# A change to a kernel

A Trainium2 kernel in Tile for eight cores. Each change is traced through the code before it is run; then its result is given, and at the end why.

## The inputs

From the reference program:

~~~python
kernel_name = 'mk_xattn_ffn_d1_seqx_r4_da2e3f'
~~~

The reference program's inputs, by name, type and shape, before any split over the cores:

~~~text
x: bfloat16 [4, 512, 256]
ctx_1024: bfloat16 [4, 512, 256]
L0_xattn_Wq: bfloat16 [256, 256]
L0_xattn_bq: bfloat16 [256]
L0_xattn_Wk: bfloat16 [256, 256]
L0_xattn_bk: bfloat16 [256]
L0_xattn_Wv: bfloat16 [256, 256]
L0_xattn_bv: bfloat16 [256]
L0_xattn_Wg: bfloat16 [256, 256]
L0_xattn_bg: bfloat16 [256]
L0_xattn_Wo: bfloat16 [256, 256]
L0_xattn_bo: bfloat16 [256]
L0_ffn_gate_w: bfloat16 [256, 8]
L0_ffn_base_wgu: bfloat16 [256, 1408]
L0_ffn_base_wd: bfloat16 [704, 256]
L0_ffn_exp_wgu: bfloat16 [8, 256, 1408]
L0_ffn_exp_wd: bfloat16 [8, 704, 256]
~~~

## The kernel

This version passes the check below.

~~~python
import numpy as np
import ml_dtypes
import concourse.bass as bass
import concourse.tile as tile
from concourse import mybir
from concourse.libnrt import (
    PhysicalAddress,
    get_dma_mask_from_physical,
    logical_to_physical_core_id,
)
F32 = mybir.dt.float32
BF = mybir.dt.bfloat16
U32 = mybir.dt.uint32
I32 = mybir.dt.int32
ACTF = mybir.ActivationFunctionType
ALU = mybir.AluOpType
AX = mybir.AxisListType
P = 128
E = 256
HD = 16
I = 704
NE = 8
NJ = 6
C = 128
FLAG_AT = 4
NM = 11
def input_shard_spec():
    return {
        "x": (("core_a", "core_b"), "hbm", None),
        "ctx_1024": (("core_a", "core_b"), None, None),
    }
def _consts():
    c = np.zeros((P, 4 * P), np.float32)
    c[:, 0:P] = np.eye(P)
    c[:, P:2 * P] = np.triu(np.ones((P, P)), 1)
    c[:, 2 * P:3 * P] = 1.0
    c[:, 3 * P:4 * P] = np.arange(1, P + 1)[None, :]
    return c.astype(ml_dtypes.bfloat16)
def kernel(tc: tile.TileContext, ins: dict, outs: list) -> None:
    nc = tc.nc
    out = outs[0]
    x_in = ins["x"]
    ctx_in = ins["ctx_1024"]
    Wq, Wk, Wv = ins["L0_xattn_Wq"], ins["L0_xattn_Wk"], ins["L0_xattn_Wv"]
    Wg, Wo = ins["L0_xattn_Wg"], ins["L0_xattn_Wo"]
    bq, bk, bv = ins["L0_xattn_bq"], ins["L0_xattn_bk"], ins["L0_xattn_bv"]
    bg, bo = ins["L0_xattn_bg"], ins["L0_xattn_bo"]
    gate_w = ins["L0_ffn_gate_w"]
    bwgu, bwd = ins["L0_ffn_base_wgu"], ins["L0_ffn_base_wd"]
    ewgu, ewd = ins["L0_ffn_exp_wgu"], ins["L0_ffn_exp_wd"]
    cdram = nc.inline_tensor(_consts(), name="kconsts")
    ET = mybir.EngineType
    with tc.sbuf_pool(name="keep", bufs=1) as keep, tc.sbuf_pool(name="work", bufs=2) as work, \
            tc.psum_pool(name="ps", bufs=1) as ps, \
            tc.manual_schedule(engines={ET.PE, ET.Activation, ET.DVE, ET.Pool, ET.SP}):
        def bank(b, shape, dt, name):
            return ps.tile(shape, dt, name=name, offset=2048 * b)
        kept = {}
        def kt(shape, dt, name):
            if name not in kept:
                kept[name] = keep.tile(shape, dt, name=name)
            return kept[name]
        cst = keep.tile([P, 4 * P], BF, name="cst")
        ident = cst[:, 0:P]
        utri = cst[:, P:2 * P]
        ones = cst[:, 2 * P:3 * P]
        iota1 = cst[:, 3 * P:4 * P]
        one1 = cst[0:1, 2 * P:2 * P + 1]
        xs = keep.tile([P, 2, E], BF, name="xs")
        cown = keep.tile([P, 2, E], BF, name="cown")
        coth = keep.tile([P, E], BF, name="coth")
        wq = keep.tile([P, 2, E], BF, name="wq")
        wk = keep.tile([P, 2, E], BF, name="wk")
        wqp = keep.tile([P, 2, 2 * E], BF, name="wqp")
        wkp = keep.tile([P, 2, 2 * E], BF, name="wkp")
        wv = keep.tile([P, 2, E], BF, name="wv")
        wg = keep.tile([P, 2, E], BF, name="wg")
        wo = keep.tile([P, 2, E + 16], BF, name="wo")
        brow = keep.tile([1, 1, E], BF, name="brow")
        bgrow = keep.tile([1, 3 * P], BF, name="bgrow")
        borow = keep.tile([1, E + 16], BF, name="borow")
        bpad = keep.tile([8, P], BF, name="bpad")
        bcol = keep.tile([P, 8], F32, name="bcol")
        gw = keep.tile([P, 2, NE], BF, name="gw")
        vv = keep.tile([P, 4, 8, HD + 1], BF, name="vv")
        warm = keep.tile([P, 512], BF, name="warm")
        mhalf = keep.tile([P, 2], F32, name="mhalf")
        dum = keep.tile([P, 2], F32, name="dum")
        pid = nc.sync.partition_id()
        half = pid % 2
        xv = x_in.rearrange("b (p t) f -> p (b t) f", t=2)
        cv = ctx_in.rearrange("b (h p t) f -> h p (b t) f", h=2, t=2)
        def w_view(w):
            return w.rearrange("(k p) f -> p k f", p=P)
        nc.scalar.dma_start(out=xs[:], in_=xv)
        nc.scalar.dma_start(out=cst[:], in_=cdram[:, :])
        nc.scalar.dma_start(out=wk[:], in_=w_view(Wk))
        nc.sync.dma_start(out=cown[:], in_=cv[bass.ds(half, 1)].rearrange("h p t f -> p (h t) f"))
        nc.sync.dma_start(out=coth[:], in_=cv[bass.ds(1 - half, 1), :, 1, :].rearrange("h p f -> p (h f)"))
        nc.sync.dma_start(out=wq[:], in_=w_view(Wq))
        nc.sync.dma_start(out=wv[:], in_=w_view(Wv))
        nc.sync.dma_start(out=wg[:], in_=w_view(Wg))
        nc.sync.dma_start(out=wo[:, :, 0:E], in_=w_view(Wo))
        nc.sync.dma_start(out=gw[:], in_=w_view(gate_w))
        nc.vector.memset(bpad[:], 0.0)
        nc.vector.memset(bpad[0:4, :].rearrange("g (i d) -> g i d", d=32)[:, :, HD:HD + 2], 1.0)
        nc.vector.memset(warm[:], 0.0)
        nc.vector.memset(dum[:], 0.0)
        nc.vector.memset(mhalf[:], -0.5)
        nc.vector.memset(wkp[:], 0.0)
        nc.vector.memset(wqp[:], 0.0)
        nc.vector.memset(vv[:, :, :, HD:HD + 1], 2.0)
        for i, b in enumerate((bk, bq)):
            nc.gpsimd.dma_start(out=bpad[4 * i:4 * i + 4, :].rearrange("g (i d) -> g i d", d=32)[:, :, 0:HD], in_=b.rearrange("(g i d) -> g i d", g=4, d=HD))
        nc.gpsimd.dma_start(out=brow[0:1, 0, :], in_=bv.rearrange("(o f) -> o f", o=1))
        nc.gpsimd.dma_start(out=bgrow[0:1, P:], in_=bg.rearrange("(o f) -> o f", o=1))
        nc.gpsimd.dma_start(out=borow[0:1, 0:E], in_=bo.rearrange("(o f) -> o f", o=1))
        nc.scalar.activation(out=dum[:, 1:2], in_=dum[:, 0:1], func=ACTF.Exp)
        wdh = keep.tile([P, NE + 1, E], BF, name="wdh")
        wgu_t, wd_t = [], []
        for e in range(NE + 1):
            wt = keep.tile([P, 2, 2 * I], BF, name=f"wgu{e}")
            dt_ = keep.tile([P, 5, E], BF, name=f"wd{e}")
            srcg = bwgu if e == 0 else ewgu[e - 1]
            srcd = bwd if e == 0 else ewd[e - 1]
            nc.sync.dma_start(out=wt[:], in_=w_view(srcg))
            if e == 0:
                nc.sync.dma_start(out=wdh[64:128, 0, :], in_=bwd[0:64, :])
            nc.sync.dma_start(out=dt_[:], in_=srcd[64:704, :].rearrange("(j p) f -> p j f", p=P))
            if e == 0:
                nc.sync.dma_start(out=wdh[64:128, 1:, :], in_=ewd[:, 0:64, :].rearrange("e p f -> p e f"))
            wgu_t.append(wt)
            wd_t.append(dt_)
        xrT = keep.tile([P, 2, 2 * P], BF, name="xrT")
        xT = keep.tile([P, 2, 2 * P], BF, name="xT")
        cT = keep.tile([P, 2, 3 * P], BF, name="cT")
        qT = keep.tile([P, 4, 2 * P], BF, name="qT")
        kT = keep.tile([P, 4, 2 * P], BF, name="kT")
        xn = keep.tile([P, 2, E], BF, name="xn")
        gt = keep.tile([P, 3, P], F32, name="gt")
        x1 = [keep.tile([P, E], F32, name=f"x1_{t}") for t in range(2)]
        x2 = [keep.tile([P, E], BF, name=f"x2_{t}") for t in range(2)]
        x2T = [keep.tile([P, 2, P], BF, name=f"x2T_{t}") for t in range(2)]
        gx = keep.tile([P, 2, 16], BF, name="gx")
        def warmup(n, b=7):
            pw_ = bank(b, [P, 512], F32, "pwarm")
            for _ in range(n):
                nc.tensor.matmul(out=pw_[:], lhsT=warm[:, 0:P], rhs=warm[:], start=True, stop=True)
        warmup(5)
        def normalise(dst, src, mv, rs):
            nc.vector.tensor_scalar(
                out=dst, in0=src, scalar1=mv[:, 0:1], scalar2=rs[:, 0:1], op0=ALU.subtract, op1=ALU.mult)
        lna = []
        sta = keep.tile([P, 2, 6], F32, name="sta")
        mva = keep.tile([P, 2, 2], F32, name="mva")
        vea = keep.tile([P, 2], F32, name="vea")
        rsa = [keep.tile([P, 1], F32, name=f"rsa{t}") for t in range(2)]
        for t in range(2):
            nc.vector.bn_stats(out=sta[:, t, :], in_=xs[:, t, :])
        for t in range(2):
            nc.vector.bn_aggr(out=mva[:, t, :], in_=sta[:, t, :])
        for t in range(2):
            nc.vector.tensor_scalar(out=vea[:, t:t + 1], in0=mva[:, t, 1:2], scalar1=1e-5, scalar2=None, op0=ALU.add)
            nc.gpsimd.tensor_tensor(out=rsa[t][:], in0=vea[:, t:t + 1], in1=mhalf[:, 0:1], op=ALU.pow)
        nc.gpsimd.tensor_copy(out=bgrow[0:1, 0:P], in_=bgrow[0:1, P:2 * P])
        hbuf = [keep.tile([P, 6, P], BF, name=f"h{i}") for i in range(5)]
        nc.gpsimd.memset(wdh[0:64, :, :], 0.0)
        for hb in hbuf:
            nc.gpsimd.memset(hb[0:64, 0, :], 0.0)
        def pad_heads(dst, src):
            nc.vector.tensor_copy(out=dst.rearrange("p k (h d) -> p (k h) d", d=32)[:, :, 0:HD], in_=src.rearrange("p k (h d) -> p (k h) d", d=HD))
        pad_heads(wkp[:], wk[:])
        tpr = bank(6, [P, 2, 2, P], BF, "tpr")
        for k in range(2):
            for t in range(2):
                nc.tensor.transpose(out=tpr[:, k, t, :], in_=xs[:, t, k * P:(k + 1) * P], identity=ident)
        nc.scalar.copy(out=xrT[:].rearrange("p k f -> p (k f)"), in_=tpr[:].rearrange("p k t q -> p (k t q)"))
        tpbias = bank(3, [P, 8], BF, "tpbias")
        nc.tensor.transpose(out=tpbias[:], in_=bpad[:], identity=ident[0:8, 0:8])
        nc.vector.tensor_copy(out=bcol[:], in_=tpbias[:])
        tpc0 = bank(5, [P, 2, 2 * P], BF, "tpc0")
        for k in range(2):
            for t in range(2):
                nc.tensor.transpose(out=tpc0[:, k, t * P:(t + 1) * P], in_=cown[:, t, k * P:(k + 1) * P], identity=ident)
        nc.scalar.copy(out=cT[:, :, 0:2 * P], in_=tpc0[:])
        tpc1 = bank(4, [P, 2, P], BF, "tpc1")
        for k in range(2):
            nc.tensor.transpose(out=tpc1[:, k, :], in_=coth[:, k * P:(k + 1) * P], identity=ident)
        warmup(1)
        for t in range(2):
            normalise(xn[:, t, :], xs[:, t, :], mva[:, t, :], rsa[t])
            if t == 0:
                pad_heads(wqp[:], wq[:])
        tpx = bank(1, [P, 2, 2, P], BF, "tpx")
        for t in range(2):
            for k in range(2):
                nc.tensor.transpose(out=tpx[:, k, t, :], in_=xn[:, t, k * P:(k + 1) * P], identity=ident)
        nc.vector.tensor_copy(out=xT[:].rearrange("p k f -> p (k f)"), in_=tpx[:].rearrange("p k t q -> p (k t q)"))
        def k_proj(pk, gs):
            for n, g in enumerate(gs):
                c0 = 0 if g < 2 else P
                for k in range(2):
                    nc.tensor.matmul(out=pk[:, n, :], lhsT=wkp[:, k, g * P:(g + 1) * P], rhs=cT[:, k, c0:c0 + 2 * P], start=(k == 0), stop=(k == 1))
        def q_proj(pq, gs, t):
            for n, g in enumerate(gs):
                for k in range(2):
                    nc.tensor.matmul(out=pq[:, n, :], lhsT=wqp[:, k, g * P:(g + 1) * P], rhs=xT[:, k, t * P:(t + 1) * P], start=(k == 0), stop=(k == 1))
        pk0 = [bank(3 * g, [P, 1, 2 * P], F32, f"pk0_{g}") for g in range(2)]
        for g in range(2):
            k_proj(pk0[g], (g,))
        nc.scalar.activation(out=kT[:, 0, :], in_=pk0[0][:, 0, :], func=ACTF.Identity, bias=bcol[:, 0:1])
        nc.vector.tensor_scalar(out=kT[:, 1, :], in0=pk0[1][:, 0, :], scalar1=bcol[:, 1:2], scalar2=None, op0=ALU.add)
        nc.scalar.copy(out=cT[:, :, 2 * P:], in_=tpc1[:])
        pq0 = bank(2, [P, 2, P], F32, "pq0")
        q_proj(pq0, (0, 1), 0)
        nc.vector.tensor_tensor(out=qT[:, 0:2, 0:P], in0=pq0[:], in1=bcol[:, 4:6].unsqueeze(2).to_broadcast([P, 2, P]), op=ALU.add)
        pq1 = bank(6, [P, 4, P], F32, "pq1")
        q_proj(pq1, (0, 1, 2, 3), 1)
        nc.vector.tensor_tensor(out=qT[:, :, P:], in0=pq1[:], in1=bcol[:, 4:8].unsqueeze(2).to_broadcast([P, 4, P]), op=ALU.add)
        units = [(0, 0), (1, 0), (1, 1)]
        sst, pts, pos = {}, {}, {}
        def scores(u, c, nr=HD):
            qt, gg = units[u]
            ss = bank(2 * c, [P, 2, 2, 2, P], F32, "ss")
            pT = work.tile([P, 2, 2, 2, P], BF, name="pT", tag="pT", bufs=3)
            for kk in range(2):
                for hp in range(2):
                    for i in range(2):
                        r = 32 * (2 * c + i)
                        g = 2 * gg + hp
                        nc.tensor.matmul(
                            out=ss[:, i, hp, kk, :], lhsT=kT[r:r + nr, g, kk * P:(kk + 1) * P],
                            rhs=qT[r:r + nr, g, qt * P:(qt + 1) * P], start=True, stop=True, tile_position=(r, 0))
            nc.scalar.activation(out=pT[:], in_=ss[:], func=ACTF.Exp, scale=float(HD) ** -0.5)
            pts[u, c] = pT
        def pv(u, c):
            qt, gg = units[u]
            if c == 0:
                pos[u] = bank((5, 4, 5)[u], [P, 8, HD + 1], F32, "po")
            for i in range(2):
                for hp in range(2):
                    h = 4 * hp + 2 * c + i
                    for kk in range(2):
                        nc.tensor.matmul(
                            out=pos[u][:, h, :], lhsT=pts[u, c][:, i, hp, kk, :],
                            rhs=vv[:, 2 * gg + kk, h, :], start=(kk == 0), stop=(kk == 1))
        aT = [keep.tile([P, 2, P], BF, name=f"aT{u}") for u in range(3)]
        rec3 = keep.tile([P, 3, 8], F32, name="rec3")
        hl = [[keep.tile([P, P], BF, name=f"hl{u}_{s}") for s in range(2)] for u in range(3)]
        def gated_ops(u, late_eng):
            po = pos[u]
            rec = rec3[:, u, :].unsqueeze(2)
            on = work.tile([P, 8, HD], F32, name="on", tag="on")
            ag = work.tile([P, P], F32, name="ag", tag="ag")
            onf = on[:].rearrange("p h d -> p (h d)")
            def gate(eng, dst):
                if eng is nc.vector:
                    eng.scalar_tensor_tensor(out=dst[:], in0=gt[:, u, :], scalar=1.0, in1=onf, op0=ALU.add, op1=ALU.mult)
                else:
                    eng.tensor_tensor(out=dst[:], in0=gt1[u][:], in1=onf, op=ALU.mult)
            return [
                lambda: nc.vector.reciprocal(out=rec, in_=po[:, :, HD:HD + 1]),
                lambda: nc.vector.tensor_tensor(out=on[:], in0=po[:, :, 0:HD], in1=rec.to_broadcast([P, 8, HD]), op=ALU.mult),
                lambda: gate(nc.vector, hl[u][0]),
                lambda: (gate(late_eng, ag),
                         nc.gpsimd.tensor_tensor(out=hl[u][1][:], in0=ag[:], in1=hl[u][0][:], op=ALU.subtract)),
            ]
        def a_transposes(u, b, s, copy=nc.vector.tensor_copy):
            tp = bank(b, [P, P], BF, "tpa")
            nc.tensor.transpose(out=tp[:], in_=hl[u][s][:], identity=ident)
            copy(out=aT[u][:, s, :], in_=tp[:])
        def out_proj(t, b):
            px = bank(b, [P, E], F32, "px")
            us = [u for u in range(3) if units[u][0] == t]
            nc.tensor.matmul(out=px[:], lhsT=ones[0:1, :], rhs=borow[0:1, 0:E], start=True, stop=False)
            for u in us:
                nc.tensor.matmul(out=px[:], lhsT=aT[u][:, 0, :], rhs=wo[:, units[u][1], 0:E], start=False, stop=(u == us[-1]))
            return px
        def raw_logits(t, b):
            pl = bank(b, [P, 2 * NE], F32, "pl")
            us = [u for u in range(3) if units[u][0] == t]
            nc.tensor.matmul(out=pl[:], lhsT=ones[0:1, :], rhs=borow[0:1, E:], start=True, stop=False)
            for k in range(2):
                nc.tensor.matmul(out=pl[:], lhsT=xrT[:, k, t * P:(t + 1) * P], rhs=gx[:, k, :], start=False, stop=False)
            for s in range(2):
                for u in us:
                    nc.tensor.matmul(out=pl[:], lhsT=aT[u][:, s, :], rhs=wo[:, units[u][1], E:], start=False, stop=(s == 1 and u == us[-1]))
            return pl
        gxf = keep.tile([P, 2, NE], F32, name="gxf")
        m2f = keep.tile([P, 2, NE], F32, name="m2f")
        woT = keep.tile([P, 2, E], BF, name="woT")
        boc = keep.tile([P, 2], BF, name="boc")
        brf = keep.tile([1, NE], F32, name="brf")
        pms = keep.tile([P, 18], F32, name="pms")
        m2s = keep.tile([P, 3, 16], F32, name="m2s")
        def split(dst, src):
            nc.gpsimd.tensor_copy(out=dst[..., 0:NE], in_=src)
            nc.gpsimd.tensor_tensor(out=dst[..., NE:2 * NE], in0=src, in1=dst[..., 0:NE], op=ALU.subtract)
        def consts_a():
            pm = bank(7, [P, 18], F32, "pm")
            pwt = bank(4, [P, 2, E], BF, "pwt")
            for k in range(2):
                nc.tensor.matmul(out=pm[:, 0:NE], lhsT=ones, rhs=gw[:, k, :], start=(k == 0), stop=(k == 1))
            for k in range(2):
                nc.tensor.matmul(out=pm[:, 16 + k:17 + k], lhsT=borow[0:1, k * P:(k + 1) * P], rhs=one1, start=True, stop=True)
            nc.vector.tensor_copy(out=pms[:, 0:NE], in_=pm[:, 0:NE])
            nc.vector.tensor_copy(out=boc[:], in_=pm[:, 16:18])
            for kg in range(2):
                for kf in range(2):
                    nc.tensor.transpose(out=pwt[:, kg, kf * P:(kf + 1) * P], in_=wo[:, kf, kg * P:(kg + 1) * P], identity=ident)
            nc.vector.tensor_copy(out=woT[:], in_=pwt[:])
            nc.gpsimd.tensor_scalar(out=pms[:, 0:NE], in0=pms[:, 0:NE], scalar1=-1.0 / E, scalar2=None, op0=ALU.mult)
            nc.gpsimd.tensor_tensor(out=gxf[:], in0=gw[:], in1=pms[:, 0:NE].unsqueeze(1).to_broadcast([P, 2, NE]), op=ALU.add)
            split(gx[:], gxf[:])
        def consts_b():
            pm2 = bank(7, [P, 3, 16], F32, "pm2")
            for kf in range(2):
                for kg in range(2):
                    nc.tensor.matmul(out=pm2[:, kf, :], lhsT=woT[:, kg, kf * P:(kf + 1) * P], rhs=gx[:, kg, :], start=(kg == 0), stop=(kg == 1))
            for kg in range(2):
                nc.tensor.matmul(out=pm2[0:1, 2, :], lhsT=boc[:, kg:kg + 1], rhs=gx[:, kg, :], start=(kg == 0), stop=(kg == 1))
            nc.vector.tensor_copy(out=m2s[:, 0:2, :], in_=pm2[:, 0:2, :])
            nc.vector.tensor_copy(out=m2s[0:1, 2, :], in_=pm2[0:1, 2, :])
            nc.gpsimd.tensor_tensor(out=m2f[:], in0=m2s[:, 0:2, 0:NE], in1=m2s[:, 0:2, NE:], op=ALU.add)
            nc.gpsimd.tensor_tensor(out=brf[:], in0=m2s[0:1, 2, 0:NE], in1=m2s[0:1, 2, NE:], op=ALU.add)
            split(wo[:, :, E:], m2f[:])
            split(borow[0:1, E:], brf[:])
        iot8 = keep.tile([P, NE], F32, name="iot8")
        nc.gpsimd.tensor_scalar(out=iot8[:], in0=iota1[:, 0:NE], scalar1=-1.0, scalar2=None, op0=ALU.add)
        scores(0, 0)
        scores(0, 1)
        consts_a()
        pvv = bank(5, [P, 4, P], F32, "pvv")
        nc.tensor.matmul(out=pvv[:].rearrange("p (g t) f -> p g t f", g=2), lhsT=ones[0:1, :], rhs=brow[0:1, 0, :].rearrange("o (g f) -> o g f", g=2).unsqueeze(2).to_broadcast([1, 2, 2, P]), start=True, stop=False)
        for b in range(4):
            g, blk = b // 2, b // 2 + b % 2
            for k in range(2):
                nc.tensor.matmul(out=pvv[:, b, :], lhsT=cT[:, k, blk * P:(blk + 1) * P], rhs=wv[:, k, g * P:(g + 1) * P], start=False, stop=(b == 3 and k == 1))
        nc.vector.tensor_copy(out=vv[:, :, :, 0:HD], in_=pvv[:].rearrange("p b (h d) -> p b h d", d=HD))
        scores(1, 0)
        pk1 = bank(4, [P, 2, 2 * P], F32, "pk1")
        k_proj(pk1, (2, 3))
        nc.vector.tensor_tensor(out=kT[:, 2:4, :], in0=pk1[:], in1=bcol[:, 2:4].unsqueeze(2).to_broadcast([P, 2, 2 * P]), op=ALU.add)
        pv(0, 0)
        scores(1, 1)
        warmup(1, 6)
        consts_b()
        pg = bank(6, [P, 3, P], F32, "pg")
        nc.tensor.matmul(out=pg[:], lhsT=ones[0:1, :], rhs=bgrow[0:1, :], start=True, stop=False)
        for u, (t, f) in enumerate(units):
            for k in range(2):
                nc.tensor.matmul(out=pg[:, u, :], lhsT=xT[:, k, t * P:(t + 1) * P], rhs=wg[:, k, f * P:(f + 1) * P], start=False, stop=(u == 2 and k == 1))
        nc.scalar.activation(out=gt[:], in_=pg[:], func=ACTF.Tanh, scale=0.5)
        gt1 = [keep.tile([P, P], F32, name=f"gt1_{u}") for u in range(2)]
        for u in range(2):
            nc.gpsimd.tensor_scalar(out=gt1[u][:], in0=gt[:, u, :], scalar1=1.0, scalar2=None, op0=ALU.add)
        pv(0, 1)
        scores(2, 0)
        for op in gated_ops(0, nc.gpsimd):
            op()
        pv(1, 0)
        scores(2, 1)
        warmup(3)
        a_transposes(0, 6, 0)
        sel = [keep.tile([P, NE], BF, name=f"sel{t}") for t in range(2)]
        dif = [keep.tile([P, NE], F32, name=f"dif{t}") for t in range(2)]
        cw = [keep.tile([P, NE], BF, name=f"cw{t}") for t in range(2)]
        dl = [keep.tile([P, 1], F32, name=f"dl{t}") for t in range(2)]
        th = [keep.tile([P, 1], F32, name=f"th{t}") for t in range(2)]
        qpos = [keep.tile([P, NE], F32, name=f"qpos{t}") for t in range(2)]
        G = [keep.tile([P, NE, C], BF, name=f"G{t}") for t in range(2)]
        def route_ops(t, pl):
            lg = kt([P, NE], F32, f"lg{t}")
            lgs = kt([P, NE], F32, f"lgs{t}")
            m8 = kt([P, 8], F32, f"m8{t}")
            i8 = kt([P, 8], U32, f"i8{t}")
            i8f = kt([P, 2], F32, f"i8f{t}")
            oh = kt([P, 2, NE], BF, f"oh{t}")
            def one_hot(s):
                nc.vector.tensor_scalar(out=oh[:, s, :], in0=iot8[:], scalar1=i8f[:, s:s + 1], scalar2=None, op0=ALU.is_equal)
            return [
                lambda: nc.vector.tensor_copy(out=lg[:], in_=pl[:, NE:]),
                lambda: nc.vector.tensor_tensor(out=lgs[:], in0=pl[:, 0:NE], in1=lg[:], op=ALU.add),
                lambda: nc.vector.max(out=m8[:], in_=lgs[:]),
                lambda: nc.vector.max_index(out=i8[:], in_max=m8[:], in_values=lgs[:]),
                lambda: nc.vector.tensor_copy(out=i8f[:], in_=i8[:, 0:2]),
                lambda: (one_hot(0), one_hot(1)),
                lambda: (nc.vector.tensor_tensor(out=sel[t][:], in0=oh[:, 0, :], in1=oh[:, 1, :], op=ALU.add),
                         nc.gpsimd.tensor_tensor(out=dif[t][:], in0=oh[:, 0, :], in1=oh[:, 1, :], op=ALU.subtract),
                         nc.gpsimd.tensor_tensor(out=dl[t][:], in0=m8[:, 0:1], in1=m8[:, 1:2], op=ALU.subtract)),
            ]
        def ln_ops(t):
            st = kt([P, 6], F32, f"stb{t}")
            mv = kt([P, 2], F32, f"mvb{t}")
            ve = kt([P, 1], F32, f"veb{t}")
            rs = kt([P, 1], F32, f"rsb{t}")
            return mv, rs, [
                lambda: nc.vector.bn_stats(out=st[:], in_=x1[t][:]),
                lambda: nc.vector.bn_aggr(out=mv[:], in_=st[:]),
                lambda: (nc.vector.tensor_scalar(out=ve[:], in0=mv[:, 1:2], scalar1=1e-5, scalar2=None, op0=ALU.add),
                         nc.gpsimd.tensor_tensor(out=rs[:], in0=ve[:], in1=mhalf[:, 0:1], op=ALU.pow)),
            ]
        def interleave(*lists):
            for i in range(max(len(l) for l in lists)):
                for l in lists:
                    if i < len(l):
                        l[i]()
        def positions(t, b):
            pp = bank(b, [P, NE], F32, "pp")
            if t == 1:
                nc.tensor.matmul(out=pp[:], lhsT=ones, rhs=sel[0][:], start=True, stop=False)
            nc.tensor.matmul(out=pp[:], lhsT=utri, rhs=sel[t][:], start=(t == 0), stop=True)
            nc.vector.scalar_tensor_tensor(out=qpos[t][:], in0=pp[:], scalar=1.0, in1=sel[t][:], op0=ALU.add, op1=ALU.mult)
        def onehots(t, es):
            for e in es:
                nc.vector.tensor_scalar(out=G[t][:, e, :], in0=iota1, scalar1=qpos[t][:, e:e + 1], scalar2=None, op0=ALU.is_equal)
        def weights(t, rs):
            nc.gpsimd.tensor_tensor(out=dl[t][:], in0=dl[t][:], in1=rs[:], op=ALU.mult)
            nc.scalar.activation(out=th[t][:], in_=dl[t][:], func=ACTF.Tanh, scale=0.5)
            nc.vector.scalar_tensor_tensor(out=cw[t][:], in0=dif[t][:], scalar=th[t][:, 0:1], in1=sel[t][:], op0=ALU.mult, op1=ALU.add)
        def x2_transposes(t, b, copy=nc.vector.tensor_copy):
            tp = bank(b, [P, 2, P], BF, "tpb")
            for k in range(2):
                nc.tensor.transpose(out=tp[:, k, :], in_=x2[t][:, k * P:(k + 1) * P], identity=ident)
            copy(out=x2T[t][:], in_=tp[:])
        nh = [0]
        okc = keep.tile([P, 40], BF, name="okc")
        clamp = keep.tile([P, 3, 8], F32, name="clamp")
        low = keep.tile([1, 1], F32, name="low")
        flag = keep.tile([1, 1], I32, name="flag")
        def check_cols():
            nc.gpsimd.tensor_scalar(out=clamp[:], in0=rec3[:], scalar1=1e-30, scalar2=1e25, op0=ALU.max, op1=ALU.min)
            nc.gpsimd.tensor_tensor(out=clamp[:], in0=clamp[:], in1=rec3[:], op=ALU.subtract)
            nc.gpsimd.tensor_scalar(out=okc[:, 0:24].rearrange("p (u h) -> p u h", u=3), in0=clamp[:], scalar1=0.0, scalar2=None, op0=ALU.is_equal)
            for t in range(2):
                nc.gpsimd.tensor_scalar(out=okc[:, 24 + 8 * t:32 + 8 * t], in0=qpos[t][:], scalar1=C + 0.5, scalar2=None, op0=ALU.is_lt)
        def gate_up(w, rhs, b0, run=True, check=False):
            u = (w, rhs, [bank(b0 + i, [P, 4, P], F32, f"gu{i}") for i in range(3)])
            if not run:
                return u
            for i in range(3):
                gu_mm(u, i)
            if check:
                nc.tensor.matmul(out=u[2][2][0:1, 3, 0:40], lhsT=ones[:, 0:1], rhs=okc[:], start=True, stop=True)
            h = gu_act(u)
            swiglu_mult(h)
            if check:
                nc.vector.tensor_reduce(out=low[:], in_=u[2][2][0:1, 3, 0:40], axis=AX.X, op=ALU.min)
                nc.vector.tensor_scalar(out=flag[:], in0=low[:], scalar1=P - 0.5, scalar2=None, op0=ALU.is_lt)
            return h[2]
        def gu_mm(u, i):
            w, rhs, gu = u
            for m in range(4 * i, min(NM, 4 * i + 4)):
                for k in range(2):
                    nc.tensor.matmul(out=gu[i][:, m % 4, :], lhsT=wgu_t[w][:, k, m * P:(m + 1) * P], rhs=rhs(k), start=(k == 0), stop=(k == 1))
        def gu_act(u, h=None):
            gu = u[2]
            sl = work.tile([P, 6, P], BF, name="sl", tag="sl")
            if h is None:
                h = hbuf[nh[0] % 4]
                nh[0] += 1
            nc.scalar.activation(out=sl[64:128, 0:4, :], in_=gu[0][0:64, :, :], func=ACTF.Silu)
            nc.scalar.activation(out=sl[0:64, 1:5, :], in_=gu[0][64:128, :, :], func=ACTF.Silu)
            nc.scalar.activation(out=sl[64:128, 4:6, :], in_=gu[1][0:64, 0:2, :], func=ACTF.Silu)
            nc.scalar.activation(out=sl[0:64, 5:6, :], in_=gu[1][64:128, 0:1, :], func=ACTF.Silu)
            return gu, sl, h
        def swiglu_mult_pool(b):
            gu, sl, h = b
            u = keep.tile([P, 6, P], BF, name="ub")
            nc.scalar.copy(out=u[:, 1:3, :], in_=gu[1][:, 2:4, :])
            nc.scalar.copy(out=u[64:128, 0, :], in_=gu[1][64:128, 1, :])
            nc.scalar.copy(out=u[:, 3:6, :], in_=gu[2][:, 0:3, :])
            return [
                lambda: nc.gpsimd.tensor_tensor(out=h[64:128, 0, :], in0=u[64:128, 0, :], in1=sl[64:128, 0, :], op=ALU.mult),
                lambda: nc.gpsimd.tensor_tensor(out=h[:, 1:3, :], in0=u[:, 1:3, :], in1=sl[:, 1:3, :], op=ALU.mult),
                lambda: nc.gpsimd.tensor_tensor(out=h[:, 3:6, :], in0=u[:, 3:6, :], in1=sl[:, 3:6, :], op=ALU.mult),
            ]
        def swiglu_mult(b, eng=nc.vector):
            gu, sl, h = b
            eng.tensor_tensor(out=h[64:128, 0, :], in0=gu[1][64:128, 1, :], in1=sl[64:128, 0, :], op=ALU.mult)
            eng.tensor_tensor(out=h[:, 1:3, :], in0=gu[1][:, 2:4, :], in1=sl[:, 1:3, :], op=ALU.mult)
            eng.tensor_tensor(out=h[:, 3:6, :], in0=gu[2][:, 0:3, :], in1=sl[:, 3:6, :], op=ALU.mult)
        def down(w, h, out, start, stop):
            for j in range(6):
                rhs = wdh[:, w, :] if j == 0 else wd_t[w][:, j - 1, :]
                nc.tensor.matmul(out=out, lhsT=h[:, j, :], rhs=rhs, start=(start and j == 0), stop=(stop and j == 5))
        pv(1, 1)
        px = out_proj(0, 6)
        nc.vector.tensor_tensor(out=x1[0][:], in0=px[:], in1=xs[:, 0, :], op=ALU.add)
        pv(2, 0)
        warmup(1)
        a_transposes(0, 0, 1)
        pl = raw_logits(0, 1)
        pv(2, 1)
        warmup(2)
        mv20, rs20, ops = ln_ops(0)
        g1 = gated_ops(1, nc.gpsimd)
        interleave(ops[:2] + [ops[2]], g1[:2])
        route = route_ops(0, pl)
        g2 = gated_ops(2, nc.vector)
        interleave(g1[2:], route[:2], g2[:2])
        a_transposes(1, 4, 0)
        normalise(x2[0][:], x1[0][:], mv20, rs20)
        warmup(3)
        nc.scalar.activation(out=dum[:, 1:2], in_=dum[:, 0:1], func=ACTF.Silu)
        interleave(g2[2:], route[2:])
        a_transposes(2, 3, 0, nc.scalar.copy)
        x2_transposes(0, 6, nc.scalar.copy)
        a_transposes(1, 4, 1, nc.scalar.copy)
        px = out_proj(1, 5)
        nc.vector.tensor_tensor(out=x1[1][:], in0=px[:], in1=xs[:, 1, :], op=ALU.add)
        positions(0, 6)
        a_transposes(2, 4, 1, nc.scalar.copy)
        pl = raw_logits(1, 3)
        ub0 = gate_up(0, lambda k: x2T[0][:, k, :], 0, False)
        for i in range(3):
            gu_mm(ub0, i)
        mv21, rs21, ops = ln_ops(1)
        nmr = keep.tile([P, 1], F32, name="nmr")
        ops.append(lambda: (
            nc.gpsimd.tensor_scalar(out=nmr[:], in0=mv21[:, 0:1], scalar1=rs21[:, 0:1], scalar2=-1.0, op0=ALU.mult, op1=ALU.mult),
            nc.scalar.activation(out=x2[1][:], in_=x1[1][:], func=ACTF.Identity, scale=rs21[:, 0:1], bias=nmr[:, 0:1])))
        interleave(ops, route_ops(1, pl))
        hb0 = gu_act(ub0)
        onehots(0, range(0, 2))
        positions(1, 5)
        onehots(0, range(2, 4))
        onehots(1, range(0, 4))
        warmup(2)
        x2_transposes(1, 6, nc.scalar.copy)
        xg = [keep.tile([P, 2, 4, C], BF, name=f"xg{i}") for i in range(2)]
        GT = [keep.tile([P, 4, 2, P], BF, name=f"GT{i}") for i in range(2)]
        wsl = keep.tile([P, NE], F32, name="wsl")
        def gather(i, k, b):
            pgx = bank(b, [P, 4 * C], F32, "pgx")
            for t in range(2):
                nc.tensor.matmul(out=pgx[:], lhsT=x2[t][:, k * P:(k + 1) * P], rhs=G[t][:, 4 * i:4 * i + 4, :].rearrange("p e c -> p (e c)"), start=(t == 0), stop=(t == 1))
            dst = xg[i][:, k].rearrange("p e c -> p (e c)")
            if k == 0:
                nc.vector.tensor_copy(out=dst, in_=pgx[:])
            else:
                nc.scalar.copy(out=dst, in_=pgx[:])
        def slot_weights():
            pw = bank(6, [P, NE], F32, "pw")
            for e in range(NE):
                for t in range(2):
                    nc.tensor.matmul(out=pw[:, e:e + 1], lhsT=G[t][:, e, :], rhs=cw[t][:, e:e + 1], start=(t == 0), stop=(t == 1))
            nc.vector.tensor_scalar(out=wsl[:], in0=pw[:], scalar1=0.5, scalar2=None, op0=ALU.mult)
        def g_transposes(i, b, copy=nc.scalar.copy):
            tpg = bank(b, [P, 4, 2, P], BF, "tpg")
            for e in range(4):
                for t in range(2):
                    nc.tensor.transpose(out=tpg[:, e, t, :], in_=G[t][:, 4 * i + e, :], identity=ident)
            copy(out=GT[i][:], in_=tpg[:])
        def slots_down(e, h):
            py = bank(6, [P, E], F32, "py")
            down(e + 1, h, py[:], True, True)
            y = work.tile([P, E], BF, name="y", tag="y")
            nc.vector.tensor_scalar(out=y[:], in0=py[:], scalar1=wsl[:, e:e + 1], scalar2=None, op0=ALU.mult)
            return y
        def combine(e, y, acc, last=False):
            for t in range(2):
                nc.tensor.matmul(out=acc[:, t, :], lhsT=GT[e // 4][:, e % 4, t, :], rhs=y[:], start=False, stop=(last and t == 1))
        def expert(e, run=True, flag_at=None):
            return gate_up(e + 1, lambda k: xg[e // 4][:, k, e % 4, :], 0 if e > 0 and e % 2 == 0 else 3, run, e == flag_at)
        def run_all(ops):
            for op in ops:
                op()
        def row_max(u):
            qt, gg = units[u]
            for hp in range(2):
                g = 2 * gg + hp
                mx = kt([P, 4], F32, "mx")
                L = kt([P, 4, 32], BF, "L")
                nc.vector.memset(L[:], 0.0)
                for i in range(4):
                    r = 32 * i
                    s_ = bank(i, [P, 2 * P], F32, "srow")
                    nc.tensor.matmul(out=s_[:], lhsT=qT[r:r + HD, g, qt * P:(qt + 1) * P], rhs=kT[r:r + HD, g, :], start=True, stop=True, tile_position=(r, 0))
                    nc.vector.tensor_reduce(out=mx[:, i:i + 1], in_=s_[:], axis=AX.X, op=ALU.max)
                nc.vector.tensor_scalar(out=L[:, :, HD], in0=mx[:], scalar1=-1.0, scalar2=None, op0=ALU.mult)
                nc.vector.scalar_tensor_tensor(out=L[:, :, HD + 1], in0=mx[:], scalar=-1.0, in1=L[:, :, HD], op0=ALU.mult, op1=ALU.subtract)
                tl = bank(4, [P, P], BF, "tl")
                nc.tensor.transpose(out=tl[:], in_=L[:].rearrange("p i d -> p (i d)"), identity=ident)
                qs = qT[:, g, qt * P:(qt + 1) * P]
                nc.vector.tensor_tensor(out=qs, in0=qs, in1=tl[:], op=ALU.add)
        fin = keep.tile([P, 2, E], BF, name="fin")
        def finish(acc):
            for t in range(2):
                nc.vector.tensor_tensor(out=fin[:, t, :], in0=acc[:, t, :], in1=x1[t][:], op=ALU.add)
        def safe_forward():
            for u in range(3):
                row_max(u)
                for c in range(2):
                    scores(u, c, HD + 2)
                    pv(u, c)
                run_all(gated_ops(u, nc.vector))
                for s in range(2):
                    a_transposes(u, 6, s)
            for t in range(2):
                px = out_proj(t, 6)
                nc.vector.tensor_tensor(out=x1[t][:], in0=px[:], in1=xs[:, t, :], op=ALU.add)
                pl = raw_logits(t, 0)
                mv, rs, ops = ln_ops(t)
                run_all(ops + route_ops(t, pl))
                normalise(x2[t][:], x1[t][:], mv, rs)
                positions(t, 1)
                weights(t, rs)
                x2_transposes(t, 6)
            acc = bank(7, [P, 2, E], F32, "acc")
            for t in range(2):
                h = gate_up(0, lambda k: x2T[t][:, k, :], 0)
                down(0, h, acc[:, t, :], t == 0, False)
            for p in range(2):
                if p:
                    for t in range(2):
                        nc.vector.tensor_scalar(out=qpos[t][:], in0=qpos[t][:], scalar1=float(-C), scalar2=None, op0=ALU.add)
                for t in range(2):
                    onehots(t, range(NE))
                for i in range(2):
                    for k in range(2):
                        gather(i, k, 3 + k)
                    g_transposes(i, 6)
                slot_weights()
                for e in range(NE):
                    combine(e, slots_down(e, expert(e)), acc, p == 1 and e == NE - 1)
            finish(acc)
        hs, ys = {}, {}
        onehots(1, range(4, 8))
        gather(0, 0, 3)
        gather(0, 1, 4)
        hmul = swiglu_mult_pool(hb0)
        weights(0, rs20)
        weights(1, rs21)
        onehots(0, range(4, 8))
        g_transposes(0, 6)
        hs[0] = expert(0)
        for op in hmul:
            op()
        check_cols()
        ub1 = gate_up(0, lambda k: x2T[1][:, k, :], 0, False)
        for i in range(3):
            gu_mm(ub1, i)
        slot_weights()
        gather(1, 1, 7)
        gather(1, 0, 6)
        hb1 = gu_act(ub1, hbuf[4])
        ue1 = expert(1, False)
        for i in range(3):
            gu_mm(ue1, i)
        g_transposes(1, 7, nc.vector.tensor_copy)
        swiglu_mult(hb1)
        he1 = gu_act(ue1)
        swiglu_mult(he1)
        hs[1] = he1[2]
        ys[0] = slots_down(0, hs[0])
        acc = bank(7, [P, 2, E], F32, "acc")
        down(0, hb0[2], acc[:, 0, :], True, False)
        for e in range(2, NE):
            hs[e] = expert(e, flag_at=FLAG_AT)
            combine(e - 2, ys[e - 2], acc)
            ys[e - 1] = slots_down(e - 1, hs[e - 1])
        down(0, hb1[2], acc[:, 1, :], False, False)
        combine(NE - 2, ys[NE - 2], acc)
        ys[NE - 1] = slots_down(NE - 1, hs[NE - 1])
        combine(NE - 1, ys[NE - 1], acc, True)
        flag_v = nc.values_load(flag[0:1, 0:1], engines=[ET.PE, ET.Activation, ET.DVE, ET.Pool, ET.SP], min_val=0, max_val=1)
        finish(acc)
        with tc.If(flag_v > 0, preferred_fallthrough_block=False):
            safe_forward()
        every = keep.tile([P, 8, 2 * E], BF, name="every")
        ov = out.rearrange("b (h p t) f -> p (b h) (t f)", h=2, t=2)
        fin2 = fin[:].rearrange("p t f -> p (t f)")
        def core_of(logical, node):
            return logical_to_physical_core_id(logical, node, trn_type="TRN2")
        groups = ((1, 2, 4), (5, 6), (3, 7))
        group_of = {r: i for i, g in enumerate(groups) for r in g}
        with tc.collective(replica_groups=[list(range(8))], shared_outs=[every[:]], sems=len(groups)) as cc:
            for arm in tc.SwitchCoreId([ET.Pool, ET.SP, ET.Activation], n=256):
                node = arm.node_id_4 & 1
                rank = arm.logical % 8
                first = arm.logical - rank
                root = core_of(first, node)
                masks = [get_dma_mask_from_physical(core_of(first + r, node), root) for r in range(8)]
                if rank == 0:
                    nc.sync.dma_start(out=ov[:, 0], in_=fin2)
                    cc.wait_entry_barrier(synchronizes=[every[:]])
                    for i, g in enumerate(groups):
                        cc.wait_inc(cc.sems[i], sum(bin(masks[r]).count("1") for r in g), acquire=[every[:, r, :] for r in g])
                        r = 0
                        while r < len(g):
                            n = 2 if r + 1 < len(g) and g[r + 1] == g[r] + 1 else 1
                            eng = nc.scalar if r else nc.sync
                            eng.dma_start(out=ov[:, g[r]:g[r] + n], in_=every[:, g[r]:g[r] + n])
                            r += n
                else:
                    pa = PhysicalAddress.from_phys(root)
                    cc.remote_dma(
                        every[:, rank, :], fin2, remote_sem=cc.sems[group_of[rank]], pid=pa.pnc, routing_id=arm.pa.rid,
                        dma_engine_mask=masks[rank])
~~~

## The check

Each version is built for the chip and then run in the instruction-level simulator with its race detector on. The run must end, and the outputs must be finite and agree with the reference within bounds. A version can fail by a data race, a semaphore race, a deadlock, NaN or inf, wrong values, a read of memory that it has not written, or a refusal by the build. The simulator fills memory that was never written with NaN and refuses most reads of bytes that still belong to an earlier tile. Tile gives a tile its slot at its first write; tiles of one tag take their slots in the order in which the code first writes them, while other ready work may be reordered; a deadlock over slots is found when the kernel is built.

## Change 1, to the kernel above

~~~diff
--- before.py
+++ after.py
@@ -22,6 +22,7 @@
 NE = 8
 NJ = 6
 C = 128
+SHIFT = -80.0
 FLAG_AT = 4
 NM = 11
 def input_shard_spec():
@@ -85,6 +86,7 @@
         vv = keep.tile([P, 4, 8, HD + 1], BF, name="vv")
         warm = keep.tile([P, 512], BF, name="warm")
         mhalf = keep.tile([P, 2], F32, name="mhalf")
+        shift = keep.tile([P, 1], F32, name="shift")
         dum = keep.tile([P, 2], F32, name="dum")
         pid = nc.sync.partition_id()
         half = pid % 2
@@ -107,6 +109,7 @@
         nc.vector.memset(warm[:], 0.0)
         nc.vector.memset(dum[:], 0.0)
         nc.vector.memset(mhalf[:], -0.5)
+        nc.vector.memset(shift[:], SHIFT)
         nc.vector.memset(wkp[:], 0.0)
         nc.vector.memset(wqp[:], 0.0)
         nc.vector.memset(vv[:, :, :, HD:HD + 1], 2.0)
@@ -231,7 +234,7 @@
                         nc.tensor.matmul(
                             out=ss[:, i, hp, kk, :], lhsT=kT[r:r + nr, g, kk * P:(kk + 1) * P],
                             rhs=qT[r:r + nr, g, qt * P:(qt + 1) * P], start=True, stop=True, tile_position=(r, 0))
-            nc.scalar.activation(out=pT[:], in_=ss[:], func=ACTF.Exp, scale=float(HD) ** -0.5)
+            nc.scalar.activation(out=pT[:], in_=ss[:], func=ACTF.Exp, scale=float(HD) ** -0.5, bias=shift[:, 0:1] if nr == HD else 0.0)
             pts[u, c] = pT
         def pv(u, c):
             qt, gg = units[u]
@@ -429,7 +432,7 @@
         low = keep.tile([1, 1], F32, name="low")
         flag = keep.tile([1, 1], I32, name="flag")
         def check_cols():
-            nc.gpsimd.tensor_scalar(out=clamp[:], in0=rec3[:], scalar1=1e-30, scalar2=1e25, op0=ALU.max, op1=ALU.min)
+            nc.gpsimd.tensor_scalar(out=clamp[:], in0=rec3[:], scalar1=1e-30, scalar2=1e30, op0=ALU.max, op1=ALU.min)
             nc.gpsimd.tensor_tensor(out=clamp[:], in0=clamp[:], in1=rec3[:], op=ALU.subtract)
             nc.gpsimd.tensor_scalar(out=okc[:, 0:24].rearrange("p (u h) -> p u h", u=3), in0=clamp[:], scalar1=0.0, scalar2=None, op0=ALU.is_equal)
             for t in range(2):
@@ -605,6 +608,7 @@
                 run_all(ops + route_ops(t, pl))
                 normalise(x2[t][:], x1[t][:], mv, rs)
                 positions(t, 1)
+                nc.vector.scalar_tensor_tensor(out=qpos[t][:], in0=sel[t][:], scalar=96.0, in1=qpos[t][:], op0=ALU.mult, op1=ALU.add)
                 weights(t, rs)
                 x2_transposes(t, 6)
             acc = bank(7, [P, 2, E], F32, "acc")
~~~

### Trace

1. Hunks in order.
   - New `SHIFT = -80.0`.
   - New keep tile `shift`, [P,1] F32.
   - A DVE memset fills it.
   - `scores` gives its Exp a bias of `shift[:, 0:1]` when `nr == HD`, else 0.0. It reads the `ss` banks and writes tag `pT`.
   - `check_cols` raises its upper clamp from 1e25 to 1e30 (`clamp`, `okc`).
   - `safe_forward` adds 96·`sel` to `qpos[t]` after `positions(t, 1)`.

2. The tile `shift`: who writes it first? `nc.vector.memset(shift[:], SHIFT)` covers the whole tile, and it stands ahead of every `scores` call. Tile derives the DVE-to-ACT wait from that write. The Trainium skill (ScalarE page) says an ACTIVATE computes func(scale·in + bias) with the bias an immediate or a [128,1] per-partition pointer, so both forms are legal. One float per partition is small growth.

3. Does the fast path overflow or vanish? exp(-80) is about 1.8e-35, and bf16 keeps normals down to 1.2e-38, so weights survive for scaled scores above about -7. `vv[..., HD]` is 2.0. With 256 keys and scores around zero, the denominator is about 2·256·1.8e-35 = 9e-33 and `rec` about 1.1e32, below 3.4e38. `po * rec` brings the value back to ordinary size. No inf arises for ordinary scores.

4. What does the check do then? min(1.1e32, 1e30) = 1e30, and the subtraction leaves about -1e32, finite. `is_equal` 0.0 gives 0, so a column of `okc` sums below 127.5 and `flag` = 1, within `max_val=1`. `safe_forward` therefore probably runs. Where the mean of exp(score) passes about 108 for every row and head, and no expert has more than 128 tokens, the flag stays 0. There the sums exceed 5e-31, weights lost near 1e-38 are negligible, and the fast result stands. So either branch must be right.

5. Attention in the fallback. `nr` = 18 selects bias 0.0. `bpad[0:4]` holds 1.0 at columns 16 and 17, so `kT` rows r+16 and r+17 are 1; `qT` has 0 there until `row_max` adds -max as a high and a low part. Units (0,0), (1,0), (1,1) touch distinct `qT` slices, so nothing is added twice. `srow` uses banks 0..3, one per row tile; `ss` is 4096 B, two banks per c, with i choosing the bank. No two row tiles of these matmuls meet in one bank; the PSUM page of the Trainium skill says that different row tiles cannot access one bank at the same time.

6. Stale state in the fallback? `aT`, `rec3`, `hl` and `x1` are rewritten, and the fast `finish(acc)` precedes the `If`. `raw_logits` reads `wo[:, :, E:]`, `gx` and `borow`, left unchanged since `consts_b`. `check_cols` read the fast `rec3` and `qpos` earlier. `gated_ops(u, nc.vector)` avoids `gt1`, which has only two entries. These reads all find written data.

7. The +96 on `qpos`. Unselected entries are 0 + 0 = 0, and `iota1` starts at 1, so no match. Selected positions 1..n become 97..n+96. Pass p=0 matches 97..128, that is 32 tokens; p=1 subtracts 128, and tokens 33..160 match 1..128, while unselected entries become -128. Every value is exact in F32, and the iota is exact in bf16. Tokens past 160 would be lost. Is that possible? 256 tokens with two choices over 8 experts average 64 each; 160 would need extreme skew. `sel` is binary and `out` equals `in1` exactly, on DVE. Both `positions` calls read only `sel`, so the addition at t=0 leaves t=1 untouched.

8. Accumulation over both passes. `down(0, h, acc[:, 0, :], True, ...)` clears bank 7; t=1 with start False finds clear bits and overwrites. All `combine` calls add, the last stopping at p=1, e=7. Other banks in use are 0..6, so `acc` stays open untouched. `xg`, `GT`, `wsl` and `y` are rewritten per pass, and Tile tracks those accesses. An empty slot gathers zero columns and has `wsl` 0.

9. Cores may branch differently, but the collective follows the `If`, and `fin` is written on both branches before `remote_dma`. No semaphore count changes.

10. Weighing. The change forces the exact fallback with deliberately shifted slots, and its arithmetic closes. The riskiest new access is the `qpos` addition, closed by the two-pass loop with `scalar1=float(-C)`, barring more than 160 tokens on one expert. The rest of the risk is a fallback seldom run before. The forecast is a pass.

Verdict before the run: it passes the check (chance of passing: 82 in 100).

### Result

The version passed the check.

## Why change 1 passed

A near version produced NaN or inf:

~~~text
concourse.bass_interp.WorkerFailure: Worker process crashed during simulation: 1 (exit code 1), 2 (exit code 1), 3 (exit code 1), 4 (exit code 1), 5 (exit code 1), 6 (exit code 1), 7 (exit code 1), 8 (exit code 1)
Worker 1 raised bass_rust.NonfiniteError: dt.float32@ss_310_set:[[1024, 128], [1, 1024]]_acted has 56033 nonfinite elements, 42.749786376953125%
(The other workers' errors are in this exception's `raised`, and on stderr.)
~~~

From that version to this one:

~~~diff
--- before.py
+++ after.py
@@ -23,4 +23,5 @@
 NJ = 6
 C = 128
+SHIFT = -80.0
 FLAG_AT = 4
 NM = 11
@@ -86,4 +87,5 @@
         warm = keep.tile([P, 512], BF, name="warm")
         mhalf = keep.tile([P, 2], F32, name="mhalf")
+        shift = keep.tile([P, 1], F32, name="shift")
         dum = keep.tile([P, 2], F32, name="dum")
         pid = nc.sync.partition_id()
@@ -108,4 +110,5 @@
         nc.vector.memset(dum[:], 0.0)
         nc.vector.memset(mhalf[:], -0.5)
+        nc.vector.memset(shift[:], SHIFT)
         nc.vector.memset(wkp[:], 0.0)
         nc.vector.memset(wqp[:], 0.0)
@@ -232,5 +235,5 @@
                             out=ss[:, i, hp, kk, :], lhsT=kT[r:r + nr, g, kk * P:(kk + 1) * P],
                             rhs=qT[r:r + nr, g, qt * P:(qt + 1) * P], start=True, stop=True, tile_position=(r, 0))
-            nc.scalar.activation(out=pT[:], in_=ss[:], func=ACTF.Exp, scale=float(HD) ** -0.5 * (1000 if nr == HD else 1))
+            nc.scalar.activation(out=pT[:], in_=ss[:], func=ACTF.Exp, scale=float(HD) ** -0.5, bias=shift[:, 0:1] if nr == HD else 0.0)
             pts[u, c] = pT
         def pv(u, c):
@@ -430,5 +433,5 @@
         flag = keep.tile([1, 1], I32, name="flag")
         def check_cols():
-            nc.gpsimd.tensor_scalar(out=clamp[:], in0=rec3[:], scalar1=1e-30, scalar2=1e25, op0=ALU.max, op1=ALU.min)
+            nc.gpsimd.tensor_scalar(out=clamp[:], in0=rec3[:], scalar1=1e-30, scalar2=1e30, op0=ALU.max, op1=ALU.min)
             nc.gpsimd.tensor_tensor(out=clamp[:], in0=clamp[:], in1=rec3[:], op=ALU.subtract)
             nc.gpsimd.tensor_scalar(out=okc[:, 0:24].rearrange("p (u h) -> p u h", u=3), in0=clamp[:], scalar1=0.0, scalar2=None, op0=ALU.is_equal)
~~~

It could most easily break at the Exp in `scores`. The fast pass reads raw scores with no row maximum removed, so a large argument gives inf and a very negative one empties the denominator.

The near version used `scale=float(HD) ** -0.5 * (1000 if nr == HD else 1)`, a scale of 250. An fp32 exp overflows above about 88.7, so a raw score of 0.355 sufficed. The message reports 56033 of 131072 elements of an activation on `ss` nonfinite; that is likely a fast-path `scores` call, since the factor is 1 in the fallback.

This version uses `scale=float(HD) ** -0.5, bias=shift[:, 0:1] if nr == HD else 0.0`. Overflow now needs a raw score above about 675. exp(-80) is about 1.8e-35, still normal in bf16, so 2·256 such weights give about 9.2e-33 and a reciprocal near 1.1e32, which is finite. `nc.vector.memset(shift[:], SHIFT)` writes the bias before any read.

If the scaled scores spread normally about zero, 42.7% of them above 0.0887 means a standard deviation near 0.5, so the mean of exp(score) likely lies far below the 108 needed to keep the flag at 0. The fallback then likely ran. There `for p in range(2)` with `scalar1=float(-C)` covers positions moved by 96. These figures come from the code's arithmetic and the message.

On a chip. No chip run of this version is shown, and a pass in the simulator leaves that open.

The trace in hindsight. Step 3 decided the case: the shifted weights stay normal and the reciprocal finite. Its "ordinary scores" was a guess about inputs; the near version's count of 56033 supports it, since only 42.7% of one activation passed the overflow point at scale 250. Step 4's "probably runs" gains the same support, though no printed line shows the branch taken. The pass agrees with the closing of steps 5 to 8 if the fallback ran. Step 7's limit of 160 tokens per expert was not exceeded in any way the check could see; a larger skew is not run.

To carry over. When a softmax's fixed scale or shift changes, work out the score at which exp overflows and the size of the denominator's reciprocal, then check that the path its guard selects gives the right result by itself.
